# A change to a kernel

A Trainium2 kernel in raw Bass. Each change is traced through the code before it is run; then its result is given, and at the end why.

## The inputs

From the reference program:

~~~python
kernel_name = 'mk_dlrm_tower_d1_rec_r8_a25f33'
~~~

The reference program's inputs, by name, type and shape:

~~~text
dense_ctx: float32 [512, 16]
ids: int32 [512, 32]
tbl_0: float32 [125000, 64]
tbl_1: float32 [125000, 64]
tbl_2: float32 [125000, 64]
tbl_3: float32 [1250, 64]
tbl_4: float32 [1000, 64]
tbl_5: float32 [12500, 64]
tbl_6: float32 [12500, 64]
tbl_7: float32 [12500, 64]
tbl_8: float32 [1250, 64]
tbl_9: float32 [1250, 64]
tbl_10: float32 [1000, 64]
tbl_11: float32 [1250, 64]
tbl_12: float32 [1250, 64]
tbl_13: float32 [1000, 64]
tbl_14: float32 [1250, 64]
tbl_15: float32 [1250, 64]
tbl_16: float32 [1000, 64]
tbl_17: float32 [1250, 64]
tbl_18: float32 [1250, 64]
tbl_19: float32 [1000, 64]
tbl_20: float32 [1250, 64]
tbl_21: float32 [1250, 64]
tbl_22: float32 [1250, 64]
tbl_23: float32 [1250, 64]
tbl_24: float32 [1250, 64]
tbl_25: float32 [12500, 64]
tbl_26: float32 [1250, 64]
tbl_27: float32 [12500, 64]
tbl_28: float32 [12500, 64]
tbl_29: float32 [1250, 64]
tbl_30: float32 [12500, 64]
tbl_31: float32 [1250, 64]
W_top1: float32 [272, 512]
b_top1: float32 [512]
W_top2: float32 [512, 256]
b_top2: float32 [256]
W_top3: float32 [256, 1]
L0_rec_W0: float32 [128, 1024]
L0_rec_b0: float32 [128]
L0_rec_W1: float32 [128, 4096]
L0_rec_b1: float32 [128]
~~~

## The kernel

This version passes the check below. Lines that stand in the diff are not repeated here, as marked.

~~~python
import concourse.bass as bass
from concourse import mybir
from contextlib import ExitStack
import numpy as np
B = 512
M = 32
D = 64
O = 128
HALF = M // 2
SHIFTS = 4
LAST = 4
PAIRS = SHIFTS * HALF + LAST
GRAM = HALF // 2
COLS = PAIRS + GRAM + 1
VCOLS = PAIRS + 1
UNIT = 32
SUB = UNIT // 2
GROUP = 8
UNITS = 4
CHUNK = UNIT * UNITS
CHUNKS = B // CHUNK
# ... lines 22 to 32 stand in the diff
    with ExitStack() as ctx:
        def sb(name, cols, dt=F32):
            return ctx.enter_context(nc.sbuf_tensor(name, [128, cols], dt))
        def sem(name):
            return ctx.enter_context(nc.semaphore(name))
        def at(t, col, dims, part=0, parts=128):
            row = t[:, :].ap[0][0]
            return bass.AP(t[:, :].tensor, part * row + col, [[row, parts]] + dims)
        t_sb = sb("t_sb", 2 * COLS * CHUNK)
        coef = sb("coef", VCOLS * O)
        coef_t_at = COLS * CHUNK
        rows = sb("rows", UNITS * TILES * D)
        prod = [sb(f"prod{n}", SUB // 2 * 4 * COLS) for n in range(4)]
        xx = [sb(f"xx{n}", SUB * 2 * M) for n in range(2)]
        w1_sb = sb("w1_sb", M * O)
        w0p_sb = sb("w0p_sb", 4 * VCOLS)
# ... lines 49 to 55 stand in the diff
        y_sb = sb("y_sb", B)
        cin_bias = sb("cin_bias", 4)
        top_bias = sb("top_bias", 6)
        top3_sb = sb("top3_sb", 2)
        idx = sb("idx", ALL * TILES, I32)
        cross = coef
        pair_in, cross_in, base_in = 0, 2 * 4 * VCOLS, 2 * 4 * VCOLS + 4 * HALF * HALF
        ids_in = base_in + idx.shape[1]
        top1_at, top1d_at = 0, 2 * TOP1
        top2_at = top1d_at + TOP1
        dense_at = top2_at + 4 * TOP2
        z_at = dense_at + B
# ... lines 68 to 80 stand in the diff
        small_in_sb = sem("small_in_sb")
        top_in_sb = sem("top_in_sb")
        w0g_in_sb = sem("w0g_in_sb")
        idx_ready = sem("idx_ready")
        ident_zero, ident_ready = sem("ident_zero"), sem("ident_ready")
        gathered = [sem(f"gathered{s}") for s in range(UNITS)]
        xt_done = sem("xt_done")
        xx_ready = sem("xx_ready")
        gram_ready = sem("gram_ready")
        prod_ready = sem("prod_ready")
        fills_ready = sem("fills_ready")
        w0_ready = sem("w0_ready")
# ... lines 93 to 102 stand in the diff
        coef_tr = sem("coef_tr")
        coef_ready = [sem(f"coef_ready{n}") for n in range(2)]
        l1_done, l1_ready = sem("l1_done"), sem("l1_ready")
# ... lines 106 to 116 stand in the diff
            if n > 0:
                eng.wait_ge(s, n)
        block = ctx.enter_context(nc.Block())
        @block.sync
        def _(sp):
            sp.dma_start(at(t_sb, ids_in, [[1, idx.shape[1]]]).bitcast(I32), ids).then_inc(ids_in_sb, 16)
            sp.dma_start(at(t_sb, pair_in, [[1, 2 * 4 * VCOLS]]), w0p).then_inc(w0p_in_sb, 16)
            for n, (x0, x1) in enumerate(zip(W1_PARTS, W1_PARTS[1:])):
                sp.dma_start(w1_sb[:, x0 * O:x1 * O], w1t[:, x0 * O:x1 * O]).then_inc(w1_in_sb[n], 16)
            sp.dma_start(at(t_sb, cross_in, [[1, 4 * HALF * HALF]]), w0x).then_inc(w0x_in_sb, 16)
            sp.dma_start(cin_bias[:, 0:2], cin_b).then_inc(small_in_sb, 16)
            sp.dma_start(top_bias[:, :], b_top).then_inc(small_in_sb, 16)
            sp.wait_ge(u_done, 2 * M)
            sp.dma_start(w0g_sb[:, :], w0g).then_inc(w0g_in_sb, 16)
# ... lines 131 to 138 stand in the diff
        def t_at(u):
            return u // UNITS % 2 * COLS * CHUNK + u % UNITS * UNIT
        def copier(group, p):
# ... lines 142 to 154 stand in the diff
            g = v // 2
            p, x0 = prod[2 * (u % 2) + g], g * SUB // 2 * 2 * M + HALF
            for n in range(GROUP // 2):
                j = GROUP // 2 * (v % 2) + n
                x = x0 + j * 2 * M
                for k in range(2):
                    for e in range(2):
                        y = (4 * j + 2 * k + e) * COLS
                        for r in range(2):
                            last = pe.matmul(bank(TG + 2 * (v % 2) + r, n * COLS, COLS, 32 * (2 * e + k), M),
                                             xx[u % 2][D * r:D * (r + 1), x:x + M],
                                             p[D * r:D * (r + 1), y:y + COLS], start=True, stop=True)
            return last
        def wide_group(pe, u, v):
            g = v // 2
            p, x0 = prod[2 * (u % 2) + g], g * SUB // 2 * 2 * M + HALF
            for n in range(2):
                for i in range(2):
                    j = 4 * (v % 2) + 2 * i + n
                    x, y = x0 + j * 2 * M, 4 * j * COLS
                    for k in range(2):
                        for r in range(2):
                            last = pe.matmul(bank(TG + 2 * (v % 2) + r, 2 * n * COLS, 2 * COLS, 32 * (2 * i + k), M),
                                             xx[u % 2][D * r:D * (r + 1), x:x + M],
                                             p[D * r:D * (r + 1), y + 2 * k * COLS:y + 2 * (k + 1) * COLS],
                                             start=True, stop=True)
            return last
        def t_group(pe, u, v):
            if v % 2 == 0:
                pe.wait_ge(gram_ready, 2 * u + v // 2 + 1)
                pe.wait_ge(prod_ready, 2 * u + v // 2 + 1)
            for n in range(2):
                wait(pe, t_copied[n], copied(n, 4 * u + v - 1))
            last = (narrow_group if u < UNITS else wide_group)(pe, u, v)
            last.then_inc(t_done, 1)
        def copy_t(eng, copy, n, u, v):
# ... lines 191 to 197 stand in the diff
                dst = at(t_sb, t_at(u) + v * GROUP // 2, [[CHUNK, COLS], [SUB, 2], [1, GROUP // 2]])
                copy(dst, src).then_inc(t_copied[n], 1)
            for p in range(2 if u >= UNITS else 0):
                if copier(4 * u + v, p) != n:
                    continue
                for e in range(2):
                    src = at(psum, (TG + 2 * (v % 2)) * BANK + e * COLS, [[1, COLS], [BANK, 2], [2 * COLS, 2]], D * p, D)
                    dst = at(t_sb, t_at(u) + v * GROUP + 4 * p, [[CHUNK, COLS], [2, 2], [1, 2]], D * e, D)
                    last = copy(dst, src)
                last.then_inc(t_copied[n], 1)
        def act_copy_t(act, u, v):
            copy_t(act, lambda o, i: act.activation(o, i, ACT.Copy), 0, u, v)
# ... lines 210 to 236 stand in the diff
            if n >= len(W_BANKS):
                by = W_BY[n - len(W_BANKS)]
                pe.wait_ge(u_copied[by], W_BY[:n - len(W_BANKS) + 1].count(by))
        def pair_product(pe, x):
            if x in W1_PARTS:
                pe.wait_ge(w1_in_sb[W1_PARTS.index(x)], 16)
            if x == 0:
                pe.wait_ge(w0_ready, 1)
            w_bank_free(pe, x)
            pe.matmul(bank(W_BANKS[x % len(W_BANKS)], 0, 4 * VCOLS), w1_sb[:, x * O:(x + 1) * O], w0p_sb[:, :],
                      start=True, stop=True).then_inc(u_done, 1)
        def cross_product(pe, x):
            if x == 0:
                pe.wait_ge(w0_ready, 2)
            w_bank_free(pe, M + x)
            k, y = divmod(x, HALF)
            c = (2 * k * HALF + y) * HALF
            pe.matmul(bank(W_BANKS[(M + x) % len(W_BANKS)], 0, HALF * HALF), w1_sb[:, x * O:(x + 1) * O],
                      w0x_sb[:, c:c + HALF * HALF], start=True, stop=True).then_inc(u_done, 1)
        def copy_pairs(eng, copy, x):
            eng.wait_ge(u_done, x + 1)
            src = at(psum, W_BANKS[x % len(W_BANKS)] * BANK, [[VCOLS, 4], [1, VCOLS]])
            copy(at(t_sb, coef_t_at + x, [[M, 4], [128, VCOLS]]), src).then_inc(u_copied[PAIR_BY[x]], 1)
        def copy_cross(eng, copy, x):
            eng.wait_ge(u_done, M + x + 1)
            copy(cross[:, x * HALF * HALF:(x + 1) * HALF * HALF],
                 bank(W_BANKS[(M + x) % len(W_BANKS)], 0, HALF * HALF)).then_inc(u_copied[CROSS_BY[x]], 1)
        XS, KS = HALF * HALF, HALF ** 3
        def add_cross(dve, e, i, k, dims, src, src_dims):
            dst = coef_t_at + i * 128 + 2 * M * e + HALF + HALF * k
            return dve.tensor_tensor(at(t_sb, dst, dims), at(t_sb, dst, dims),
                                     at(cross, k * KS + src, src_dims), ALU.add)
        def fold_first(dve, k):
            for e in range(2):
                add_cross(dve, e, 0, k, [[HALF * 128, SHIFTS], [128, HALF], [1, HALF]],
                          SHIFTS * e * HALF, [[HALF, SHIFTS], [XS, HALF], [1, HALF]])
                last = add_cross(dve, e, SHIFTS * HALF, k, [[128, LAST], [1, HALF]],
                                 LAST * e * XS + HALF // 2 * HALF, [[XS, LAST], [1, HALF]])
            last.then_inc(fold_step, 1)
        def fold_second(dve, k, shifts):
            for s in shifts:
                e, i = divmod(s, SHIFTS)
                for h, n in ((0, HALF - s), (HALF - s, s)) if s else ():
                    last = add_cross(dve, e, i * HALF + h, k, [[128, n], [1, HALF]],
                                     (h + s) % HALF * XS + (HALF - s) * HALF, [[XS, n], [1, HALF]])
            for e in range(2 if 0 in shifts else 0):
                last = add_cross(dve, e, SHIFTS * HALF, k, [[128, LAST], [1, HALF]],
                                 (HALF // 2 + LAST * e) * XS + HALF // 2 * HALF, [[XS, LAST], [1, HALF]])
            last.then_inc(fold_step, 1)
        def transpose_coef(pe, n):
            if n < HALF and n % 4 == 0:
                pe.wait_ge(fold_step, FOLDED + 1 + n // 4)
            if n >= 4:
                pe.wait_ge(coef_ready[COPIER[n - 4]], COPIER[:n - 3].count(COPIER[n - 4]))
            for i in range(4 * n, min(4 * n + 4, VCOLS)):
                c = coef_t_at + i * 128
                last = pe.matmul(bank(C_BANKS[n % 4], (i - 4 * n) * 128, 128), t_sb[:, c:c + 128],
                                 ident[:, :], is_transpose=True, start=True, stop=True)
            last.then_inc(coef_tr, 1)
        def copy_coef(eng, copy, n):
            eng.wait_ge(fold_step, 2 if n < HALF // 2 else FOLDED + SHIFTS)
# ... lines 298 to 342 stand in the diff
            return L2_LAST[j] if c == END else bank(TOP, j * CHUNK, CHUNK)
        def l3_out(c):
            return L3_LAST if c == END else bank(TOP, 2 * CHUNK, CHUNK, 0, 1)
# ... lines 346 to 359 stand in the diff
                for n in range(2):
                    w, z = top1_at + n * TOP1 + 128 * j, z_at + n * B + c * CHUNK
                    last = pe.matmul(l1_out(c, j), w1_sb[:, w:w + 128], w1_sb[:, z:z + CHUNK], start=False, stop=(n == 1))
                if c == END or j == TOP1 // 128 - 1:
                    last.then_inc(l1_done, 1)
        def l1_relu(act, c):
            for j in range(TOP1 // 128):
                act.wait_ge(l1_done, c + 1 + (j if c == END else 0))
                act.activation(hid1[c % 2][:, j * CHUNK:(j + 1) * CHUNK], l1_out(c, j), ACT.Relu,
                               bias=top_bias[:, j:j + 1]).then_inc(l1_ready, 1)
        def l2(pe, c):
            for j in range(TOP2 // 128):
                for n in range(TOP1 // 128):
                    if j == 0 and (c == END or n == 0):
                        pe.wait_ge(l1_ready, TOP1 // 128 * c + (n + 1 if c == END else TOP1 // 128))
                    w = top2_at + n * TOP2 + 128 * j
                    last = pe.matmul(l2_out(c, j), w1_sb[:, w:w + 128], hid1[c % 2][:, n * CHUNK:(n + 1) * CHUNK],
                                     start=(n == 0), stop=(n == 3))
                if c == END or j == TOP2 // 128 - 1:
                    last.then_inc(l2_done, 1)
        def l2_relu(act, c):
            for j in range(TOP2 // 128):
                act.wait_ge(l2_done, c + 1 + (j if c == END else 0))
                act.activation(hid2[c % 2][:, j * CHUNK:(j + 1) * CHUNK], l2_out(c, j), ACT.Relu,
                               bias=top_bias[:, 4 + j:5 + j]).then_inc(l2_ready, 1)
        def l3(pe, c):
            for n in range(TOP2 // 128):
                if c == END or n == 0:
                    pe.wait_ge(l2_ready, TOP2 // 128 * c + (n + 1 if c == END else TOP2 // 128))
                last = pe.matmul(l3_out(c), top3_sb[:, n:n + 1], hid2[c % 2][:, n * CHUNK:(n + 1) * CHUNK],
                                 start=(n == 0), stop=(n == 1))
            last.then_inc(l3_done, 1)
        def copy_y(act, c):
# ... lines 393 to 400 stand in the diff
            pool.wait_ge(ident_zero, 1)
            pool.affine_select(out=ident[:, :], in_=ident[:, :], compare_op=ALU.not_equal, fill=1.0, base=0,
                               pattern=[[-1, 128]], channel_multiplier=1).then_inc(ident_ready, 1)
# ... lines 404 to 412 stand in the diff
                                            bass.IndirectOffsetOnAxis(ap=idx[:, g:g + 1], axis=0))\
                        .then_inc(gathered[s], 16)
        @block.tensor
        def _(pe):
            pe.wait_ge(ident_ready, 1)
            for n in range(10):
# ... lines 419 to 467 stand in the diff
            l2(pe, END)
            l3(pe, END)
        @block.scalar
        def _(act):
            def plain(o, i):
# ... lines 473 to 531 stand in the diff
            l2_relu(act, END)
            copy_y(act, END)
        @block.vector
        def _(dve):
            dve.wait_ge(ids_in_sb, 32)
            n = idx.shape[1]
            dve.tensor_tensor(idx[:, :], at(t_sb, ids_in, [[1, n]]).bitcast(I32),
                              at(t_sb, base_in, [[1, n]]).bitcast(I32), ALU.add).then_inc(idx_ready, 1)
            dve.wait_ge(w0p_in_sb, 16)
            n = 4 * VCOLS
            dve.tensor_tensor(w0p_sb[:, :], t_sb[:, pair_in:pair_in + n], t_sb[:, pair_in + n:pair_in + 2 * n],
                              ALU.add).then_inc(w0_ready, 1)
            for n in range(8):
                last = dve.memset(at(prod[n // 2], COLS * (1 + SUB * (n % 2)) - 1, [[COLS, SUB]]), 1.0)
            last.then_inc(fills_ready, 1)
            dve.wait_ge(fills_ready, 1)
# ... lines 548 to 603 stand in the diff
        for k in range(2):
            at = [(h, (h + s) % HALF) for s in range(SHIFTS * e, SHIFTS * (e + 1)) for h in range(HALF)]
            at += [(h, h + HALF // 2) for h in range(LAST * e, LAST * (e + 1))]
            out[e, k] = np.array(at) + HALF * k
    return out.reshape(4, PAIRS, 2)
def kernel(**inputs):
    import concourse.bacc as bacc
    from concourse import mybir as _mybir
    from concourse.bass_utils import run_bass_kernel_spmd
    a = {name: np.asarray(x) for name, x in inputs.items()}
    tables = [a[f"tbl_{f}"] for f in range(M)]
    starts = np.cumsum([0] + [t.shape[0] for t in tables])[:-1].astype(np.int32)
    ids = np.concatenate([
        a["ids"][:CHUNK].reshape(UNITS, 2, TILES // 2, PER_GATHER, M).transpose(3, 4, 0, 2, 1).reshape(128, -1),
        a["ids"][CHUNK:].reshape(-1, TILES // 2, 2, 2, 2, M).transpose(2, 4, 5, 0, 1, 3).reshape(128, -1)], axis=1)
    base = np.ascontiguousarray(np.broadcast_to(np.tile(starts, PER_GATHER)[:, None], ids.shape))
    w0 = a["L0_rec_W0"].reshape(O, M, M)
    w1 = a["L0_rec_W1"].reshape(O, M, O)
    pairs = _pairs()
    w0p = np.zeros((O, 2, 4, VCOLS), w0.dtype)
    w0p[:, 0, :, :PAIRS] = w0[:, pairs[..., 0], pairs[..., 1]]
    other = pairs[..., 0] != pairs[..., 1]
    w0p[:, 1, :, :PAIRS][:, other] = w0[:, pairs[..., 1], pairs[..., 0]][:, other]
    w0p[:, 0, 0, PAIRS] = a["L0_rec_b0"]
    lo, hi = slice(0, HALF), slice(HALF, M)
    w0x = np.stack([w0[:, lo, hi], w0[:, hi, lo], w0[:, hi, lo].transpose(0, 2, 1), w0[:, lo, hi].transpose(0, 2, 1)], axis=1)
    w0g = w0.reshape(O, M, 2, 2, GRAM).transpose(3, 2, 1, 4, 0).reshape(128, GRAM * O)
    arrays = {
        "table": np.concatenate(tables, axis=0),
        "ids": ids,
        "base": base,
        "w1t": w1.transpose(2, 1, 0).reshape(O, M * O),
        "w0p": w0p.reshape(O, -1),
        "w0x": w0x.reshape(O, -1),
# ... lines 638 to 648 stand in the diff
    args = [nc.dram_tensor(name, x.shape, _mybir.dt.from_np(x.dtype), kind="ExternalInput").ap()
            for name, x in arrays.items()]
    out = nc.dram_tensor("out", (4, B // 4), _mybir.dt.float32, kind="ExternalOutput").ap()
    build(nc, *args, out)
    r = run_bass_kernel_spmd(nc, [arrays], core_ids=[0])
    return r.results[0]["out"].reshape(B, 1)
~~~

## The check

Each version is built for the chip and then run in the instruction-level simulator with its race detector on. The run must end, and the outputs must be finite and agree with the reference within bounds. A version can fail by a data race, a semaphore race, a deadlock, NaN or inf, wrong values, a read of memory that it has not written, or a refusal by the build. The simulator fills memory that was never written with NaN and refuses most reads of bytes that still belong to an earlier tile. The race detector takes semaphore waits and drains, with what follows from them, as order. Queue order serves between TensorE's matmuls and transposes, except in the row-tile case below; on another engine it does not order a compute instruction's write after an earlier compute instruction's read, whatever the distance. It also counts as data races, when nothing orders them, two engines on one PSUM bank and 32-partition quadrant, reads included; two matmuls from different row tiles of one tiling mode into one bank and quadrant; and two Pool instructions in which different Q7 cores both read or both write the same 16 partitions, the cores being counted from each operand's start partition. A wait on an engine's compute instruction covers its earlier compute instructions. Most reads of SBUF or PSUM bytes last written under another tensor's name are refused, padding included.

## Change 1, to the kernel above

~~~diff
--- before.py
+++ after.py
@@ -22,11 +22,11 @@
 ALL = CHUNKS * UNITS
 PER_GATHER = 128 // M
 TILES = UNIT // PER_GATHER
+BLOCKS = [(u, 2) for u in range(0, ALL - 2, 2)] + [(ALL - 2, 1), (ALL - 1, 1)]
 TOP1, TOP2 = 512, 256
 DENSE = 16
 BANK = 512
 W1_PARTS = (0, 2, 8, 16, 24, 32)
-LATE = 8
 def build(nc, table, ids, base, w1t, w0p, w0x, w0g, cin_b, top1, top1d, top2, top3, b_top, dense, out):
     F32, I32 = mybir.dt.float32, mybir.dt.int32
     ALU, ACT = mybir.AluOpType, mybir.ActivationFunctionType
@@ -49,7 +49,7 @@
         w0x_sb = sb("w0x_sb", 2 * 2 * HALF * HALF)
         w0g_sb = w0x_sb
         ident = sb("ident", 128)
-        stack = sb("stack", 3 * UNIT)
+        stack = [sb(f"stack{n}", UNIT * n) for n in (1, 2)]
         acc_sb = [sb(f"acc_sb{n}", 2 * O) for n in range(2)]
         hid1 = [sb(f"hid1_{n}", TOP1) for n in range(2)]
         hid2 = [sb(f"hid2_{n}", TOP2) for n in range(2)]
@@ -68,13 +68,14 @@
         psum = ctx.enter_context(nc.psum_tensor("psum", [128, 8 * BANK], F32))
         def bank(n, col=0, cols=BANK, part=0, parts=128):
             return psum[part:part + parts, n * BANK + col:n * BANK + col + cols]
-        XT = 0
-        SPARE = 1
+        XT = (0, 6)
+        ACC = 1
         TG = 2
-        TOP = 6
-        UNIT_ACC = (SPARE, TOP + 1)
-        C_BANKS = (TOP, TOP + 1, SPARE, TG)
-        W_BANKS = (TG, TG + 1, TG + 2, TG + 3, TOP, TOP + 1, SPARE)
+        TOP = 7
+        ACC_BANK = [ACC] * (len(BLOCKS) - 2) + [TOP, XT[0]]
+        Z_BANK = [TOP] * (len(BLOCKS) - 3) + [ACC, XT[1], XT[1]]
+        C_BANKS = (TOP, ACC, TG, TG + 1)
+        W_BANKS = (TG, TG + 1, TG + 2, TG + 3, ACC, TOP)
         ids_in_sb = sem("ids_in_sb")
         w0p_in_sb, w0x_in_sb = sem("w0p_in_sb"), sem("w0x_in_sb")
         w1_in_sb = [sem(f"w1_in_sb{n}") for n in range(len(W1_PARTS) - 1)]
@@ -93,10 +94,10 @@
         bias_ready = sem("bias_ready")
         t_done = sem("t_done")
         t_copied = [sem(f"t_copied{p}") for p in range(2)]
-        unit_done = sem("unit_done")
+        block_done = sem("block_done")
         acc_copied = sem("acc_copied")
         z_done, z_copied = sem("z_done"), sem("z_copied")
-        stack_step, stack_ready = sem("stack_step"), sem("stack_ready")
+        stack_ready = sem("stack_ready")
         u_done = sem("u_done")
         u_copied = [sem(f"u_copied{n}") for n in range(2)]
         fold_step = sem("fold_step")
@@ -106,11 +107,11 @@
         l2_done, l2_ready = sem("l2_done"), sem("l2_ready")
         l3_done, l3_ready = sem("l3_done"), sem("l3_ready")
         stored = sem("stored")
-        PAIR_BY = [int(x % 3 == 1 and x < 24) for x in range(M)]
-        CROSS_BY = [int(x % 3 == 1 and 3 < x < 15) for x in range(M)]
+        PAIR_BY = [int(x in (1, 4, 7, 10, 17, 20, 23)) for x in range(M)]
+        CROSS_BY = [0] * M
         W_BY = PAIR_BY + CROSS_BY
         V_GROUPS = -(-VCOLS // 4)
-        COPIER = [0] * 8 + [(n + 1) % 2 for n in range(V_GROUPS - 8)]
+        COPIER = [0] * 8 + [n % 2 for n in range(8, V_GROUPS)]
         FOLDED = 3
         TOP_DMAS = 5
         def wait(eng, s, n):
@@ -131,8 +132,8 @@
             sp.dma_start(w1_sb[:, top1_at:top1_at + 2 * TOP1], top1).then_inc(top_in_sb, 16)
             sp.dma_start(w1_sb[:, top2_at:top2_at + 4 * TOP2], top2).then_inc(top_in_sb, 16)
             sp.dma_start(top3_sb[:, :], top3).then_inc(top_in_sb, 16)
-            sp.dma_start(w1_sb[0:DENSE, top1d_at:top1d_at + TOP1], top1d).then_inc(top_in_sb, 16)
-            sp.dma_start(w1_sb[0:DENSE, dense_at:dense_at + B], dense).then_inc(top_in_sb, 16)
+            sp.dma_start(w1_sb[:, top1d_at:top1d_at + TOP1], top1d).then_inc(top_in_sb, 16)
+            sp.dma_start(w1_sb[:, dense_at:dense_at + B], dense).then_inc(top_in_sb, 16)
             sp.wait_ge(l3_ready, CHUNKS)
             sp.dma_start(out, y_sb[0:1, :]).then_inc(stored, 16)
             sp.wait_ge(stored, 16)
@@ -142,13 +143,13 @@
             return int(p == 1 and group % 2 == 1)
         def copied(n, groups):
             return sum(copier(i, p) == n if i // 4 >= UNITS else p == n == 0 for i in range(groups) for p in range(2))
-        def transpose_rows(pe, u):
-            pe.wait_ge(gathered[u % UNITS], (u // UNITS + 1) * 16 * TILES)
-            wait(pe, xx_ready, 2 * u)
-            wait(pe, gram_ready, 2 * u)
-            for t in range(TILES // 2):
-                c = (u % UNITS * TILES + 2 * t) * D
-                last = pe.matmul(bank(XT, 128 * t, 128), rows[:, c:c + 2 * D], ident[:, :],
+        def transpose_rows(pe, u, g):
+            pe.wait_ge(gathered[u % UNITS], 16 * (u // UNITS * TILES + TILES // 2 * (g + 1)))
+            for ready in (xx_ready, gram_ready, prod_ready):
+                wait(pe, ready, 2 * (u - 1) + g + 1)
+            for t in range(TILES // 4):
+                c = (u % UNITS * TILES + TILES // 2 * g + 2 * t) * D
+                last = pe.matmul(bank(XT[g], 128 * t, 128), rows[:, c:c + 2 * D], ident[:, :],
                                  is_transpose=True, start=True, stop=True)
             last.then_inc(xt_done, 1)
         def narrow_group(pe, u, v):
@@ -191,7 +192,7 @@
             if u == UNITS and v < 2:
                 eng.wait_ge(coef_tr, V_GROUPS)
             if u >= 2 * UNITS:
-                eng.wait_ge(unit_done, u - 2 * UNITS + 1)
+                eng.wait_ge(block_done, (u - 2 * UNITS) // 2 + 1)
             eng.wait_ge(t_done, 4 * u + v + 1)
             if u < UNITS:
                 src = at(psum, (TG + 2 * (v % 2)) * BANK, [[1, COLS], [BANK, 2], [COLS, GROUP // 2]])
@@ -210,27 +211,28 @@
         def dve_copy_t(dve, u, v):
             copy_t(dve, dve.tensor_copy, 1, u, v)
         def act_xx(act, u, g):
-            act.wait_ge(xt_done, u + 1)
-            wait(act, t_done, 4 * (u - 1))
-            src = at(psum, XT * BANK + g * SUB // 2 * M, [[HALF, SUB], [0, 2], [1, HALF]])
+            act.wait_ge(xt_done, 2 * u + g + 1)
+            wait(act, t_done, 4 * (u - 2) + 2 * (g + 1))
+            src = at(psum, XT[g] * BANK, [[HALF, SUB], [0, 2], [1, HALF]])
             dst = at(xx[u % 2], g * SUB // 2 * 2 * M, [[M, SUB], [HALF, 2], [1, HALF]])
             act.activation(dst, src, ACT.Copy).then_inc(xx_ready, 1)
         def act_gram(act, u, g):
-            act.wait_ge(xt_done, u + 1)
+            act.wait_ge(xt_done, 2 * u + g + 1)
             wait(act, t_done, 4 * (u - 2) + 2 * (g + 1))
-            src = at(psum, XT * BANK + g * SUB // 2 * M, [[HALF, SUB], [GRAM, 2], [1, GRAM]])
+            src = at(psum, XT[g] * BANK, [[HALF, SUB], [GRAM, 2], [1, GRAM]])
             dst = at(prod[2 * (u % 2) + g], PAIRS, [[2 * COLS, SUB], [COLS, 2], [1, GRAM]])
             act.activation(dst, src, ACT.Copy).then_inc(gram_ready, 1)
         def products(dve, u, g):
             p, x, x0 = prod[2 * (u % 2) + g], xx[u % 2], g * SUB // 2 * 2 * M
+            dve.wait_ge(xt_done, 2 * u + g + 1)
             dve.wait_ge(xx_ready, 2 * u + g + 1)
             wait(dve, t_done, 4 * (u - 2) + 2 * (g + 1))
             for e in range(2):
                 dve.tensor_tensor(at(p, e * COLS, [[2 * COLS, SUB], [HALF, SHIFTS], [1, HALF]]),
-                                  at(x, x0, [[M, SUB], [0, SHIFTS], [1, HALF]]),
+                                  at(psum, XT[g] * BANK, [[HALF, SUB], [0, SHIFTS], [1, HALF]]),
                                   at(x, x0 + SHIFTS * e, [[M, SUB], [1, SHIFTS], [1, HALF]]), ALU.mult)
             dve.tensor_tensor(at(p, SHIFTS * HALF, [[2 * COLS, SUB], [COLS, 2], [1, LAST]]),
-                              at(x, x0, [[M, SUB], [LAST, 2], [1, LAST]]),
+                              at(psum, XT[g] * BANK, [[HALF, SUB], [LAST, 2], [1, LAST]]),
                               at(x, x0 + HALF // 2, [[M, SUB], [LAST, 2], [1, LAST]]), ALU.mult)\
                 .then_inc(prod_ready, 1)
         def w_bank_free(pe, n):
@@ -298,45 +300,59 @@
             c = min(4, VCOLS - 4 * n) * O
             eng.wait_ge(coef_tr, n + 1)
             copy(coef[:, 4 * n * O:4 * n * O + c], bank(C_BANKS[n % 4], 0, c)).then_inc(coef_ready[COPIER[n]], 1)
-        def unit_cin(pe, u, part):
+        def contract(pe, b, part):
+            u, units = BLOCKS[b]
             if part == 0:
                 for n in range(2):
-                    wait(pe, t_copied[n], copied(n, 4 * (u + 1)))
-                wait(pe, z_copied, u - 1)
+                    wait(pe, t_copied[n], copied(n, 4 * (u + units)))
+                if ACC_BANK[b] == ACC:
+                    wait(pe, acc_copied, b)
+                elif ACC_BANK[b] == TOP:
+                    pe.wait_ge(z_copied, b - 1)
                 for i in range(GRAM):
-                    unit_tile(pe, u, i % 4, 0, PAIRS + i, w0g_sb[:, i * O:(i + 1) * O], i < 4, i >= GRAM - 4)
+                    contract_tile(pe, b, i, GRAM, 0, PAIRS + i, w0g_sb[:, i * O:(i + 1) * O])
             for i in range(VCOLS * part // 4, VCOLS * (part + 1) // 4):
-                last = unit_tile(pe, u, i % 4, 1, i if i < PAIRS else COLS - 1, coef[:, i * O:(i + 1) * O],
-                                 i < 4, i >= VCOLS - 4)
+                last = contract_tile(pe, b, i, VCOLS, 1, i if i < PAIRS else COLS - 1, coef[:, i * O:(i + 1) * O])
             if part == 3:
-                last.then_inc(unit_done, 1)
-        def unit_tile(pe, u, j, n, col, w, start, stop):
-            c = t_at(u) + col * CHUNK
-            return pe.matmul(bank(UNIT_ACC[u % 2], n * O, O, UNIT * j, UNIT), t_sb[:, c:c + UNIT], w,
-                             start=start, stop=stop, tile_position=(0, UNIT * j))
-        def copy_acc(dve, u):
-            dve.wait_ge(unit_done, u + 1)
-            wait(dve, z_done, u - 1)
-            dve.tensor_copy(acc_sb[u % 2][:, :], bank(UNIT_ACC[u % 2], 0, 2 * O)).then_inc(acc_copied, 1)
-        def sum_z(pe, u):
-            if u == 0:
-                pe.wait_ge(stack_ready, 1)
-            pe.wait_ge(acc_copied, u + 1)
+                last.then_inc(block_done, 1)
+        def contract_tile(pe, b, i, n, half, col, w):
+            u, units = BLOCKS[b]
+            width = units * UNIT
+            places = 128 // width
+            c, j = t_at(u) + col * CHUNK, i % places * width
+            return pe.matmul(bank(ACC_BANK[b], half * O, O, j, width), t_sb[:, c:c + width], w,
+                             start=i < places, stop=i >= n - places, tile_position=(0, j))
+        def copy_acc(dve, b):
+            dve.wait_ge(block_done, b + 1)
+            wait(dve, z_done, b - 1)
+            dve.tensor_copy(acc_sb[b % 2][:, :], bank(ACC_BANK[b], 0, 2 * O)).then_inc(acc_copied, 1)
+        def z_out(b, n):
+            width = BLOCKS[b][1] * UNIT
+            return bank(Z_BANK[b], 2 * O + n * width, width)
+        def sum_z(pe, b):
+            if b == 0:
+                pe.wait_ge(stack_ready, 2)
+            pe.wait_ge(acc_copied, b + 1)
+            if Z_BANK[b] == TOP:
+                wait(pe, l3_ready, (b - 1) // 2 - 1 + 1 if b % 2 == 0 else b // 2)
+            if b > 0 and Z_BANK[b - 1] == Z_BANK[b]:
+                pe.wait_ge(z_copied, b)
             for n in range(2):
-                last = pe.matmul(bank(UNIT_ACC[u % 2], 2 * O + n * UNIT, UNIT), acc_sb[u % 2][:, n * O:(n + 1) * O],
-                                 stack[:, 0:UNIT], start=True, stop=True)
+                last = pe.matmul(z_out(b, n), acc_sb[b % 2][:, n * O:(n + 1) * O], stack[BLOCKS[b][1] - 1][:, :],
+                                 start=True, stop=True)
             last.then_inc(z_done, 1)
-        def copy_z(act, u):
-            act.wait_ge(z_done, u + 1)
+        def copy_z(act, b):
+            act.wait_ge(z_done, b + 1)
+            u, units = BLOCKS[b]
             for n in range(2):
-                last = act.activation(at(w1_sb, z_at + n * B + u * UNIT, [[1, UNIT]]),
-                                      bank(UNIT_ACC[u % 2], 2 * O + n * UNIT, UNIT),
+                last = act.activation(at(w1_sb, z_at + n * B + u * UNIT, [[1, units * UNIT]]), z_out(b, n),
                                       ACT.Identity, bias=cin_bias[:, 2 + n:3 + n])
             last.then_inc(z_copied, 1)
         END = CHUNKS - 1
         L1_LAST = [bank(TG + j, 0, CHUNK) for j in range(TOP1 // 128)]
-        L2_LAST = [bank(XT, 0, CHUNK), bank(SPARE, 0, CHUNK)]
+        L2_LAST = [bank(XT[0], 0, CHUNK), bank(ACC, 0, CHUNK)]
         L3_LAST = bank(TG, 0, CHUNK, 0, 1)
+        Z_BLOCKS = [sum(u < UNITS * (c + 1) for u, units in BLOCKS) for c in range(CHUNKS)]
         def l1_out(c, j):
             return L1_LAST[j] if c == END else bank(TOP, j * CHUNK, CHUNK)
         def l2_out(c, j):
@@ -346,14 +362,12 @@
         def l1(pe, c):
             if c == 0:
                 pe.wait_ge(top_in_sb, TOP_DMAS * 16)
-            elif c < END:
-                pe.wait_ge(l3_ready, c)
             def dense_part(j):
-                pe.matmul(l1_out(c, j), w1_sb[0:DENSE, top1d_at + 128 * j:top1d_at + 128 * (j + 1)],
-                          w1_sb[0:DENSE, dense_at + c * CHUNK:dense_at + (c + 1) * CHUNK], start=True, stop=False)
+                pe.matmul(l1_out(c, j), w1_sb[:, top1d_at + 128 * j:top1d_at + 128 * (j + 1)],
+                          w1_sb[:, dense_at + c * CHUNK:dense_at + (c + 1) * CHUNK], start=True, stop=False)
             for j in range(TOP1 // 128 if c == END else 0):
                 dense_part(j)
-            pe.wait_ge(z_copied, UNITS * (c + 1))
+            pe.wait_ge(z_copied, Z_BLOCKS[c])
             for j in range(TOP1 // 128):
                 if c < END:
                     dense_part(j)
@@ -393,8 +407,8 @@
             act.wait_ge(l3_done, c + 1)
             act.activation(y_sb[0:1, c * CHUNK:(c + 1) * CHUNK], l3_out(c), ACT.Copy).then_inc(l3_ready, 1)
         def top_step(u, n):
-            c = u // UNITS - 1
-            return c if 0 <= c < END - 1 and u % UNITS == n else None
+            c = (u - n) // UNITS
+            return c if 0 <= c < END - 1 and u == UNITS * c + n else None
         @block.gpsimd
         def _(pool):
             pool.memset(ident[:, :], 0.0).then_inc(ident_zero, 1)
@@ -404,9 +418,9 @@
             pool.wait_ge(idx_ready, 1)
             for u in range(ALL):
                 s = u % UNITS
-                if u >= UNITS:
-                    pool.wait_ge(xt_done, u - UNITS + 1)
                 for n in range(TILES):
+                    if u >= UNITS and n % (TILES // 2) == 0:
+                        pool.wait_ge(xt_done, 2 * (u - UNITS) + n // (TILES // 2) + 1)
                     c = (s * TILES + n) * D
                     g = u * TILES + n
                     pool.indirect_dma_start(rows[:, c:c + D], None, table[:, :],
@@ -419,49 +433,57 @@
                 pe.matmul(bank(TG, 0, 128), ident[:, :], ident[:, :], start=True, stop=True)
             for x in range(M):
                 pair_product(pe, x)
-                if x == 23:
-                    transpose_rows(pe, 0)
+                if x in (11, 21):
+                    transpose_rows(pe, 0, (11, 21).index(x))
             for x in range(M):
+                if x in (0, 10):
+                    transpose_rows(pe, 1, (0, 10).index(x))
                 cross_product(pe, x)
-                if x == 15:
-                    transpose_rows(pe, 1)
-            for n in range(2):
-                pe.wait_ge(u_copied[n], W_BY.count(n))
+                if x == 22:
+                    transpose_rows(pe, 2, 0)
+            pe.wait_ge(u_copied[0], W_BY.count(0))
             pe.wait_ge(fills_ready, 1)
             for v in range(4):
                 t_group(pe, 0, v)
-            transpose_rows(pe, 2)
             for n in range(V_GROUPS):
-                if C_BANKS[n % 4] == TG and n < 4:
+                if n == C_BANKS.index(TG):
                     pe.wait_ge(t_copied[0], copied(0, 3))
                 transpose_coef(pe, n)
+                if n == 10:
+                    transpose_rows(pe, 2, 1)
             for n in range(2):
                 pe.wait_ge(coef_ready[n], COPIER.count(n))
             pe.wait_ge(w0g_in_sb, 16)
             for u in range(1, ALL):
+                b = u // 2 - 1
+                if u == ALL - 1:
+                    contract(pe, b, 2)
                 for g in range(2):
                     t_group(pe, u, 2 * g)
                     t_group(pe, u, 2 * g + 1)
-                    if g == 1 and LATE <= u + 1 < ALL:
-                        transpose_rows(pe, u + 1)
-                    unit_cin(pe, u - 1, 2 * g)
-                    unit_cin(pe, u - 1, 2 * g + 1)
-                    if g == 0 and top_step(u, 2) is not None:
-                        l1(pe, top_step(u, 2))
-                    if g == 0 and top_step(u, 3) is not None:
-                        l3(pe, top_step(u, 3))
-                if u >= 2:
-                    sum_z(pe, u - 2)
-                if u + 2 < LATE:
-                    transpose_rows(pe, u + 2)
-                if top_step(u, 2) is not None:
-                    l2(pe, top_step(u, 2))
+                    if 2 < u + 1 < ALL:
+                        transpose_rows(pe, u + 1, g)
+                    if u < ALL - 1 and b >= 0:
+                        contract(pe, b, 2 * (u % 2) + g)
+                    if u == ALL - 1 and g == 0:
+                        contract(pe, b, 3)
+                        contract(pe, b + 1, 0)
+                    if g == 0 and top_step(u, 7) is not None:
+                        l1(pe, top_step(u, 7))
+                    if g == 1 and top_step(u, 7) is not None:
+                        l2(pe, top_step(u, 7))
+                    if g == 0 and top_step(u, 8) is not None:
+                        l3(pe, top_step(u, 8))
+                if u % 2 == 0 and b >= 1:
+                    sum_z(pe, b - 1)
+            for part in range(1, 4):
+                contract(pe, len(BLOCKS) - 2, part)
+            sum_z(pe, len(BLOCKS) - 3)
             for part in range(4):
-                unit_cin(pe, ALL - 1, part)
-                if part == 1:
-                    sum_z(pe, ALL - 2)
+                contract(pe, len(BLOCKS) - 1, part)
+            sum_z(pe, len(BLOCKS) - 2)
             l1(pe, END - 1)
-            sum_z(pe, ALL - 1)
+            sum_z(pe, len(BLOCKS) - 1)
             l2(pe, END - 1)
             l1(pe, END)
             l3(pe, END - 1)
@@ -473,59 +495,48 @@
                 return act.activation(o, i, ACT.Copy)
             act.dma_start(at(t_sb, base_in, [[1, idx.shape[1]]]).bitcast(I32), base).then_inc(ids_in_sb, 16)
             for x in range(M):
-                if x == 25:
-                    for g in range(2):
-                        act_xx(act, 0, g)
-                if x == 28:
-                    for g in range(2):
-                        act_gram(act, 0, g)
+                if x in (14, 24):
+                    act_xx(act, 0, (14, 24).index(x))
+                    act_gram(act, 0, (14, 24).index(x))
                 if PAIR_BY[x] == 0:
                     copy_pairs(act, plain, x)
             for x in range(M):
-                if x == 17:
-                    for g in range(2):
-                        act_xx(act, 1, g)
-                if x == 20:
-                    for g in range(2):
-                        act_gram(act, 1, g)
-                if CROSS_BY[x] == 0:
-                    copy_cross(act, plain, x)
+                if x in (2, 12):
+                    act_xx(act, 1, (2, 12).index(x))
+                    act_gram(act, 1, (2, 12).index(x))
+                copy_cross(act, plain, x)
             for v in range(4):
                 act_copy_t(act, 0, v)
             for n in range(V_GROUPS):
-                if n == 3:
-                    for g in range(2):
-                        act_xx(act, 2, g)
-                if n == 10:
-                    for g in range(2):
-                        act_gram(act, 2, g)
+                if n == 2:
+                    act_xx(act, 2, 0)
+                if n == 6:
+                    act_gram(act, 2, 0)
                 if COPIER[n] == 0:
                     copy_coef(act, plain, n)
+                if n == 14:
+                    act_xx(act, 2, 1)
+            act_gram(act, 2, 1)
             act.wait_ge(bias_ready, 1)
             for u in range(1, ALL):
                 for g in range(2):
                     act_copy_t(act, u, 2 * g)
                     act_copy_t(act, u, 2 * g + 1)
-                    if 2 < u + 1 < LATE:
-                        act_gram(act, u + 1, g)
-                    if g == 0 and top_step(u, 2) is not None:
-                        l1_relu(act, top_step(u, 2))
-                    if g == 0 and top_step(u, 3) is not None:
-                        copy_y(act, top_step(u, 3))
-                if LATE <= u + 1 < ALL:
-                    for g in range(2):
+                    if 2 < u + 1 < ALL:
                         act_xx(act, u + 1, g)
                         act_gram(act, u + 1, g)
-                if u >= 2:
-                    copy_z(act, u - 2)
-                if u + 2 < LATE:
-                    for g in range(2):
-                        act_xx(act, u + 2, g)
-                if top_step(u, 2) is not None:
-                    l2_relu(act, top_step(u, 2))
-            copy_z(act, ALL - 2)
+                    if g == 0 and top_step(u, 7) is not None:
+                        l1_relu(act, top_step(u, 7))
+                    if g == 1 and top_step(u, 7) is not None:
+                        l2_relu(act, top_step(u, 7))
+                    if g == 0 and top_step(u, 8) is not None:
+                        copy_y(act, top_step(u, 8))
+                if u % 2 == 0 and u >= 4:
+                    copy_z(act, u // 2 - 2)
+            copy_z(act, len(BLOCKS) - 3)
+            copy_z(act, len(BLOCKS) - 2)
             l1_relu(act, END - 1)
-            copy_z(act, ALL - 1)
+            copy_z(act, len(BLOCKS) - 1)
             l2_relu(act, END - 1)
             l1_relu(act, END)
             copy_y(act, END - 1)
@@ -548,56 +559,50 @@
             for x in range(M):
                 if PAIR_BY[x] == 1:
                     copy_pairs(dve, dve.tensor_copy, x)
-                if x == 13:
+                if x == 10:
                     dve.wait_ge(w0x_in_sb, 16)
                     n = HALF * HALF
                     dve.tensor_tensor(at(w0x_sb, 0, [[2 * n, 2], [n, 2], [1, n]]),
                                       at(t_sb, cross_in, [[n, 2], [0, 2], [1, n]]),
                                       at(t_sb, cross_in + 2 * n, [[n, 2], [0, 2], [1, n]]), ALU.add).then_inc(w0_ready, 1)
-            products(dve, 0, 0)
+                    products(dve, 0, 0)
             products(dve, 0, 1)
-            for x in range(M):
-                if CROSS_BY[x] == 1:
-                    copy_cross(dve, dve.tensor_copy, x)
+            dve.wait_ge(ident_ready, 1)
+            dve.tensor_tensor(stack[1][:, :], ident[:, 0:2 * UNIT], ident[:, 2 * UNIT:4 * UNIT], ALU.add)\
+                .then_inc(stack_ready, 1)
+            products(dve, 1, 0)
+            dve.wait_ge(stack_ready, 1)
+            dve.tensor_tensor(stack[0][:, :], stack[1][:, 0:UNIT], stack[1][:, UNIT:2 * UNIT], ALU.add)\
+                .then_inc(stack_ready, 1)
+            dve.wait_ge(small_in_sb, 32)
+            dve.tensor_scalar(cin_bias[:, 2:4], cin_bias[:, 0:2], float(D), None, ALU.mult).then_inc(bias_ready, 1)
+            products(dve, 1, 1)
             for n in range(2):
                 dve.wait_ge(u_copied[n], W_BY[:M + HALF].count(n))
             fold_first(dve, 0)
             dve.wait_ge(fold_step, 1)
             fold_second(dve, 0, range(2 * SHIFTS))
-            products(dve, 1, 0)
             for n in range(2):
                 dve.wait_ge(u_copied[n], W_BY.count(n))
             fold_first(dve, 1)
             dve.wait_ge(fold_step, FOLDED)
             for i in range(SHIFTS):
                 fold_second(dve, 1, (i, SHIFTS + i))
-            copies = [n for n in range(V_GROUPS) if COPIER[n] == 1]
-            for n in copies[:2]:
-                copy_coef(dve, dve.tensor_copy, n)
-            products(dve, 1, 1)
-            for n in copies[2:]:
-                copy_coef(dve, dve.tensor_copy, n)
-            dve.wait_ge(ident_ready, 1)
-            dve.tensor_tensor(at(stack, UNIT, [[UNIT, 2], [1, UNIT]]), at(ident, 0, [[UNIT, 2], [1, UNIT]]),
-                              at(ident, 2 * UNIT, [[UNIT, 2], [1, UNIT]]), ALU.add).then_inc(stack_step, 1)
-            dve.wait_ge(stack_step, 1)
-            dve.tensor_tensor(stack[:, 0:UNIT], stack[:, UNIT:2 * UNIT], stack[:, 2 * UNIT:3 * UNIT], ALU.add)\
-                .then_inc(stack_ready, 1)
-            dve.wait_ge(small_in_sb, 32)
-            dve.tensor_scalar(cin_bias[:, 2:4], cin_bias[:, 0:2], float(D), None, ALU.mult).then_inc(bias_ready, 1)
+            for n in range(V_GROUPS):
+                if COPIER[n] == 1:
+                    copy_coef(dve, dve.tensor_copy, n)
+            for g in range(2):
+                products(dve, 2, g)
             for u in range(1, ALL):
+                if u % 2 == 0 and u >= 4:
+                    copy_acc(dve, u // 2 - 2)
                 for g in range(2):
                     if u >= UNITS:
                         dve_copy_t(dve, u, 2 * g + 1)
-                    if u + 1 < LATE:
+                    if 2 < u + 1 < ALL:
                         products(dve, u + 1, g)
-                    if u >= 2 and g == 0:
-                        copy_acc(dve, u - 2)
-                for g in range(2):
-                    if LATE <= u + 1 < ALL:
-                        products(dve, u + 1, g)
-            copy_acc(dve, ALL - 2)
-            copy_acc(dve, ALL - 1)
+            for b in range(len(BLOCKS) - 3, len(BLOCKS)):
+                copy_acc(dve, b)
 def _pairs():
     out = np.zeros((2, 2, PAIRS, 2), np.int64)
     for e in range(2):
@@ -638,11 +643,11 @@
         "w0g": w0g,
         "cin_b": np.stack([a["L0_rec_b0"], a["L0_rec_b1"]], axis=1),
         "top1": a["W_top1"][:2 * O].reshape(2, O, TOP1).transpose(1, 0, 2).reshape(O, -1),
-        "top1d": a["W_top1"][2 * O:],
+        "top1d": np.pad(a["W_top1"][2 * O:], ((0, 128 - DENSE), (0, 0))),
         "top2": a["W_top2"].reshape(4, 128, TOP2).transpose(1, 0, 2).reshape(128, -1),
         "top3": a["W_top3"].reshape(2, 128).T,
         "b_top": np.concatenate([a["b_top1"].reshape(4, 128), a["b_top2"].reshape(2, 128)], axis=0).T,
-        "dense": a["dense_ctx"].T,
+        "dense": np.pad(a["dense_ctx"].T, ((0, 128 - DENSE), (0, 0))),
     }
     arrays = {name: np.ascontiguousarray(x) for name, x in arrays.items()}
     nc = bacc.Bacc("TRN2", target_bir_lowering=False, num_devices=1)
~~~

### Trace

1. Diff in order.
 - Constants: `BLOCKS` pairs units; `LATE` goes.
 - `stack` becomes two tensors, 32 and 64 columns.
 - Banks: `XT = (0, 6)`, `ACC = 1`, `TG` 2 to 5, `TOP = 7`, plus `ACC_BANK`, `Z_BANK`, `C_BANKS`, `W_BANKS`.
 - Semaphores: `block_done` for `unit_done`, `stack_step` dropped.
 - `PAIR_BY`, `CROSS_BY` and `COPIER` change who copies.
 - `top1d` and `dense` are padded to 128 rows.
 - `transpose_rows` is split by half g, one bank each, waiting on xx, gram and prod.
 - `copy_t` waits on `block_done`.
 - `act_xx` and `act_gram` read bank `XT[g]`; `products` now reads PSUM `XT[g]` as its first input.
 - `contract`, `copy_acc`, `sum_z` and `copy_z` go by block; `l1` loses an `l3_ready` wait.
 - The gather waits per half, and the PE, ACT and DVE schedules are rewritten.

2. Constants. ALL = 16, so `BLOCKS` is (0,2), (2,2) … (12,2), (14,1), (15,1), nine blocks. `ACC_BANK` is seven times 1, then 7, 0. `Z_BANK` is six times 7, then 1, 6, 6. `Z_BLOCKS` is 2, 4, 6, 9. A two-unit block has width 64 and 2 places at partitions 0 and 64, column tiles of row tile 0. Its t_sb columns, for example `t_at(2)` = 64 to 127, stay within one chunk. The gram half finishes before the second half's `start` clears the bank's bits, so its sums survive.

3. Set-up. `stack[1]` adds ident columns 0:64 and 64:128. `stack[0]` follows `wait_ge(stack_ready, 1)`, and `sum_z(0)` waits for 2. Each has a writer under its own name before use. The padded inputs fill 128 rows, and both DMAs count in `TOP_DMAS * 16`. That closes these.

4. Transposes. `transpose_rows(u, g)` waits for `xx_ready`, `gram_ready` and `prod_ready` at 2(u-1)+g+1. For u=1, g=0 that is 1, which names the three readers of the bank's earlier contents, unit 0 half 0. So the write after reads is closed. The gather for u>=4 waits for `xt_done` 2(u-4)+1 or +2 per half; for u=4 that is 1 and 2, matching the half of `rows` being refilled.

5. `products` operands. It has one PSUM input `at(psum, XT[g] * BANK, ...)` and one SBUF input `at(x, ...)`. The Trainium skill's PSUM page allows VectorE at most one PSUM tensor input, so the operand is legal. It writes prod in SBUF.

6. Who else reads bank `XT[g]` then? In the first trip, PE issues `transpose_rows(pe, 0, 0)` after x=11 and raises `xt_done` to 1. ACT at x=14 runs `act_xx(act, 0, 0)`, which reads bank 0 and raises `xx_ready` to 1. It then runs `act_gram(act, 0, 0)`, whose only wait is `xt_done` 1 and whose source is `at(psum, XT[g] * BANK, [[HALF, SUB], [GRAM, 2], [1, GRAM]])`, again bank 0 on 128 partitions.
 On DVE, `products(dve, 0, 0)` waits for `xt_done` 1 and `xx_ready` 1, then reads bank 0 on 128 partitions three times. The old version read only `x` (SBUF) there.

7. Does anything order `act_gram(0, 0)` with `products(0, 0)`? `products` waits on `xx_ready`, which is raised before `act_gram` on the ACT queue, so it covers `act_xx` alone. It has no `gram_ready` wait. `act_gram` has no `prod_ready` wait; `wait(act, t_done, 4 * (0 - 2) + 2)` is negative and gives none. Before `products(0, 0)`, DVE has run the `copy_pairs` of its x = 1, 4, 7, 10, the `w0x_in_sb` wait and the addition into `w0x_sb`. None of these waits on an ACT instruction after `act_xx`. ACT's `copy_pairs` waits on `u_done` only. PE's joint wait on `gram_ready` and `prod_ready` comes after both. So two engines read bank 0, all four quadrants, with no order in either direction. The Trainium skill's PSUM page counts ScalarE read against VectorE read on one bank and quadrant as a collision, and the check counts it as a race too.

8. Middle trip, u+1 = 9, g=0, at u=8: ACT issues `act_xx(9, 0)` then `act_gram(9, 0)`, and DVE `products(9, 0)` starts on `xx_ready` 19. `act_gram` waits for `xt_done` 19 and `t_done` 30; `products` waits for the same plus xx. There is again no mutual wait. In the last trip, unit 15, half 1 has the same form. The pattern holds in every unit of the main loop, and the natural timing places `act_gram` directly after `act_xx`, just when `products` is released.

9. The z bank. `sum_z(b)` with `Z_BANK` 7 waits for `l3_ready` at `(b - 1) // 2 - 1 + 1` for even b. For b=2 this is 0, so no wait. At u=8 PE issues `l3(0)` into bank 7, columns 256 to 383, partition 0, then at the end of u=8 `sum_z(2)` into columns 256 to 383. `copy_y(0)` on ACT reads that row after `l3_done` 1. Do other PE waits cover it? `t_group(8, 3)` needs copies through group (8,1), of which ACT makes its share before `copy_y(0)` and DVE the rest, with no wait on `copy_y(0)`. `transpose_rows(9, 1)` needs 18 on xx, gram and prod, all from u=7. `acc_copied` 3 comes from DVE behind `block_done` 3, and `z_copied` 2 from u=6. None covers it, so this is a second unordered write after read. For b=4 the wait is 1 where `copy_y(1)` raises 2, the same gap.

10. Tail. `contract(7, 0)` writes bank 7 after `z_copied` 6, raised by `copy_z(5)` in ACT's u=14 trip, which needs `z_done` 6 from PE's u=14 trip, so no cycle. `sum_z(8)` waits for `z_copied` 8, and ACT has `copy_z(7)` ahead of `l1_relu(END - 1)`. `l1(END)` waits for 9, issued before `l2_relu(END - 1)`. No deadlock shows.

11. Weighing. The collision of `act_gram` and `products` on `XT[g]` appears first, in unit 0, and lacks an edge on every schedule. The `l3_out` overlap at u=8 comes later and is of the same class. Values could look right in a sequential simulation, but the race detector should report first. A data race on a PSUM bank is the expected result.

Verdict before the run: it fails with a data race (chance of passing: 3 in 100).

### Result

The version failed with a semaphore race.

~~~text
SemaphoreRace: PE (I-524) waits for semaphore $114 gathered0 >= 64, which can be met by Pool (I-82) (incremented it to 16), Pool (I-85) (incremented it to 32), Pool (I-88) (incremented it to 48), Pool (I-91) (incremented it to 64) and also by Pool (I-94) (incremented it to 80), Pool (I-97) (incremented it to 96), Pool (I-100) (incremented it to 112), Pool (I-103) (incremented it to 128): on hardware the wait may pass after either.
~~~

## Trying a fix

The message names one counter, `gathered0`, with eight increments of 16. `TILES` is 8, so unit 0 issues eight gathers on it. The change lets `transpose_rows(pe, 0, 0)` wait for 16 * 4 = 64, meant for I-82 to I-91. Pool issues I-94 to I-103 without waiting for that transpose, so their increments can fill the 64 while a first-half gather is outstanding. The split wait `16 * (u // UNITS * TILES + TILES // 2 * (g + 1))` set it off; step 4 checked only the refill. Every unit's first half has the slip. A counter per slot and half keeps the split; waiting for all eight would undo it. The unordered `XT[g]` reads of step 7 and the `l3_ready` shortfall of step 9 are mended too.

~~~diff
--- before.py
+++ after.py
@@ -85,5 +85,5 @@
         idx_ready = sem("idx_ready")
         ident_zero, ident_ready = sem("ident_zero"), sem("ident_ready")
-        gathered = [sem(f"gathered{s}") for s in range(UNITS)]
+        gathered = [sem(f"gathered{s}") for s in range(2 * UNITS)]
         xt_done = sem("xt_done")
         xx_ready = sem("xx_ready")
@@ -145,5 +145,5 @@
             return sum(copier(i, p) == n if i // 4 >= UNITS else p == n == 0 for i in range(groups) for p in range(2))
         def transpose_rows(pe, u, g):
-            pe.wait_ge(gathered[u % UNITS], 16 * (u // UNITS * TILES + TILES // 2 * (g + 1)))
+            pe.wait_ge(gathered[2 * (u % UNITS) + g], 16 * (u // UNITS + 1) * (TILES // 2))
             for ready in (xx_ready, gram_ready, prod_ready):
                 wait(pe, ready, 2 * (u - 1) + g + 1)
@@ -226,5 +226,5 @@
             p, x, x0 = prod[2 * (u % 2) + g], xx[u % 2], g * SUB // 2 * 2 * M
             dve.wait_ge(xt_done, 2 * u + g + 1)
-            dve.wait_ge(xx_ready, 2 * u + g + 1)
+            dve.wait_ge(gram_ready, 2 * u + g + 1)
             wait(dve, t_done, 4 * (u - 2) + 2 * (g + 1))
             for e in range(2):
@@ -335,5 +335,5 @@
             pe.wait_ge(acc_copied, b + 1)
             if Z_BANK[b] == TOP:
-                wait(pe, l3_ready, (b - 1) // 2 - 1 + 1 if b % 2 == 0 else b // 2)
+                wait(pe, l3_ready, b // 2)
             if b > 0 and Z_BANK[b - 1] == Z_BANK[b]:
                 pe.wait_ge(z_copied, b)
@@ -426,5 +426,5 @@
                     pool.indirect_dma_start(rows[:, c:c + D], None, table[:, :],
                                             bass.IndirectOffsetOnAxis(ap=idx[:, g:g + 1], axis=0))\
-                        .then_inc(gathered[s], 16)
+                        .then_inc(gathered[2 * s + n // (TILES // 2)], 16)
         @block.tensor
         def _(pe):
~~~

Each half's wait now counts exactly its four gathers, and the next four on that counter follow `xt_done`, hence the wait. `gram_ready` follows both ACT reads of `XT[g]`, so `products` comes after them. `b // 2` makes `sum_z(2)` and `sum_z(4)` wait for `copy_y(0)` and `copy_y(1)`, both issued earlier in the same trip, so no cycle appears. Four more semaphores are a small addition. The remaining risk is another bank hazard in the rewritten schedules or a left-out line. Chance of passing: 77 in 100.

The patched version passed the check.

The run confirms that the patched version passes, though it was not run on a chip. Separate counters cure the race and keep the transposes split by half. The `gram_ready` and `l3_ready` hunks were not tested alone, so neither is proven. The former gives up the overlap of `act_gram` with `products` on one half. "step 4 checked only the refill" is too narrow: it also checked the bank's earlier readers.

## Why change 1 failed

The deciding rule comes from the Trainium skill's page on DMA: in-flight DMAs that share a semaphore do not show at an intermediate count which one has landed. Before the change PE waited for a unit's full 128, and `xt_done` held back the slot's next round until that wait had passed.

A chip could be harmed: by that page, the transpose could read rows not yet landed. No run shows wrong values.

The trace in hindsight. Step 4 fell short at the reader. From "The gather for u>=4 waits for `xt_done`" it checked the refill of `rows`, but never asked which gathers could meet the new partial wait. The earlier `(u // UNITS + 1) * 16 * TILES` was the count to compare with.

Step 11 therefore ranked the wrong fault first. The bank collision of steps 6 to 8 follows from the printed waits, but no message confirms it. The gap of step 9 also stands on paper: `sum_z(2)` had no `l3_ready` wait and `sum_z(4)` waited for 1. `wait(pe, l3_ready, b // 2)` makes these 1 and 2 and closes it. Neither was reported in the failing run.

To carry over. When a change splits one full-count wait on several DMAs into partial waits, list every DMA that may be in flight on that semaphore at each wait. A partial count is sound only if each increment that it does not count is ordered after the wait, or after all the increments that it counts; here the second half's gathers were ordered after neither.
